# A change to a kernel

A Trainium2 kernel in raw Bass. Each change is traced through the code before it is run; then its result is given, and at the end why.

## The inputs

From the reference program:

~~~python
kernel_name = 'mk_macaron_d1_jaxref_r8_fd63cd'
_drawn_inputs = setup_inputs
def setup_inputs(seed: int=0):
    np.random.seed(seed)
    _w = jnp.asarray
    def _L0_attn_setup():
        import jax, jax.numpy as jnp
        import numpy as np
        B, N, D = (2, 256, 128)
        H, FD, HD = (16, 16, 64)
        ENC = 64
        EPS = 1e-12
        RD = 4.0
        RRD = 2.0
        R2 = float(np.sqrt(2.0))
        def taylor_exp(x):
            x2 = (x[..., :, None] * x[..., None, :]).reshape(*x.shape[:-1], FD * FD) / R2
            return jnp.concatenate([jnp.ones_like(x[..., :1]), x / RRD, x2 / RD], axis=-1)
        key = jax.random.key(seed)
        ks = jax.random.split(key, 7)
        s = 1.0 / np.sqrt(D)
        x = jax.random.normal(ks[0], (B, N, D), dtype=jnp.float32)
        Wq = jax.random.normal(ks[1], (H * FD, D), dtype=jnp.float32) * s
        Wk = jax.random.normal(ks[2], (H * FD, D), dtype=jnp.float32) * s
        Wv = jax.random.normal(ks[3], (H * HD, D), dtype=jnp.float32) * s
        Wk_enc = jax.random.normal(ks[4], (H * FD, D), dtype=jnp.float32) * s
        Wv_enc = jax.random.normal(ks[5], (H * HD, D), dtype=jnp.float32) * s
        Wout = jax.random.normal(ks[6], (D, H * HD), dtype=jnp.float32) * s
        return {'x': x, 'Wq': Wq, 'Wk': Wk, 'Wv': Wv, 'Wk_enc': Wk_enc, 'Wv_enc': Wv_enc, 'Wout': Wout}
    _L0_attn_in = _L0_attn_setup()
    def _L0_ffn_setup():
        import jax, jax.numpy as jnp
        import numpy as np
        from math import ceil
        CAPACITY_FACTOR = 2.0
        MIN_CAPACITY = 4
        key = jax.random.key(seed)
        ks = jax.random.split(key, 4)
        B, S, D, Di, E = (4, 256, 128, 512, 8)
        x = jax.random.normal(ks[0], (B, S, D), dtype=jnp.float32)
        Wr = jax.random.normal(ks[1], (D, E), dtype=jnp.float32) * D ** (-0.5)
        W1 = jax.random.normal(ks[2], (E, D, Di), dtype=jnp.float32) * D ** (-0.5)
        b1 = jnp.zeros((E, Di), dtype=jnp.float32)
        W2 = jax.random.normal(ks[3], (E, Di, D), dtype=jnp.float32) * Di ** (-0.5)
        b2 = jnp.zeros((E, D), dtype=jnp.float32)
        return {'x': x, 'Wr': Wr, 'W1': W1, 'b1': b1, 'W2': W2, 'b2': b2}
    _L0_ffn_in = _L0_ffn_setup()
    _d = {'L0_attn_x': _L0_attn_in['x'], 'L0_attn_Wq': _L0_attn_in['Wq'], 'L0_attn_Wk': _L0_attn_in['Wk'], 'L0_attn_Wv': _L0_attn_in['Wv'], 'L0_attn_Wk_enc': _L0_attn_in['Wk_enc'], 'L0_attn_Wv_enc': _L0_attn_in['Wv_enc'], 'L0_attn_Wout': _L0_attn_in['Wout'], 'L0_ffn_Wr': _L0_ffn_in['Wr'], 'L0_ffn_W1': _L0_ffn_in['W1'], 'L0_ffn_b1': _L0_ffn_in['b1'], 'L0_ffn_W2': _L0_ffn_in['W2'], 'L0_ffn_b2': _L0_ffn_in['b2']}
    _x0 = _d['L0_attn_x']
    _d['L0_attn_x'] = jax.random.normal(jax.random.fold_in(jax.random.key(seed), 1), (16, 256, 128), dtype=_x0.dtype)
    del _x0
    return _d
def setup_inputs(seed=0):
    import zlib
    import numpy as np
    out = dict(_drawn_inputs(seed))
    spreads = {'L0_ffn_b1': (0.0, 0.1), 'L0_ffn_b2': (0.0, 0.1)}
    factors = {}
    for name, (base, spread) in spreads.items():
        noise = np.random.default_rng([zlib.crc32(name.encode()), seed]).standard_normal(out[name].shape)
        drawn = base * np.exp(spread * noise) if base else spread * noise
        out[name] = jnp.asarray(drawn.astype(out[name].dtype))
    for name, factor in factors.items():
        out[name] = (out[name] * factor).astype(out[name].dtype)
    return out
~~~

## The kernel

This version passes the check below. Parts that the changes do not touch are left out, as marked.

~~~python
from contextlib import ExitStack
import concourse.bass as bass
# ... lines 3 to 8 stand in the diff
AX_X = mybir.AxisListType.X
P = 128
B, N, D = 16, 256, 128
T = B * N
C = T // P
E = 8
K = T * 2 // E
HID = 512
HC = HID // P
SL = K // P
ROW = D + E
H, FD, HD = 16, 16, 64
ENC = 64
PAIRS = H // 2
# ... lines 23 to 29 left out
class Steps:
    def __init__(self, engine, sem, start=0):
        self.engine, self.sem, self.n = engine, sem, start
    def done(self, instruction):
        instruction.then_inc(self.sem, 1)
        self.n = self.n + 1
        return self.n
    def after(self, value=None):
        self.engine.wait_ge(self.sem, self.n if value is None else value)
def wait_unless_first(engine, sem, value):
    if not (isinstance(value, int) and value == 0):
        engine.wait_ge(sem, value)
def load_tokens(sp, xt, src, x_in):
# ... lines 43 to 50 stand in the diff
    with ExitStack() as ctx:
        def sem(n):
            return ctx.enter_context(nc.semaphore(f"{name}_{n}"))
        def sb(n, shape, dt=F32):
# ... lines 55 to 62 stand in the diff
            "count": sb("count", [P, 1], BF16), "thr_wide": sb("thr_wide", [P, P]), "thr_row": sb("thr_row", [P, E]),
            "gt": sb("gt", [P, flat], BF16), "eq": sb("eq", [P, flat], BF16), "sel": sb("sel", [P, flat], BF16),
            "before": sb("before", [P, flat], BF16), "need": sb("need", [P, E]), "need2": sb("need2", [P, E]),
# ... lines 66 to 69 left out
            "idx": sb("idx", [P, E * SL], I32), "gather_idx": [sb(f"gather_idx{u}", [P, SL], I32) for u in range(2)],
            "scatter_idx": [sb(f"scatter_idx{u}", [P, SL], I32) for u in range(2)],
            "tok": [sb(f"tok{u}", [P, SL, ROW]) for u in range(2)], "tokT": sb("tokT", [D, K]),
# ... lines 73 to 80 stand in the diff
        xn_pool_ready = sem("xn_pool_ready")
# ... lines 82 to 85 left out
        xnT_ready = sem("xnT_ready")
# ... lines 87 to 104 left out
        onehot_ready = sem("onehot_ready")
# ... lines 106 to 112 stand in the diff
        act_turn = sem("act_turn")
        pool_turn = sem("pool_turn")
        tokT_psum = sem("tokT_psum")
        tokT_ready = sem("tokT_ready")
        hidden_psum = sem("hidden_psum")
        hidden_ready = sem("hidden_ready")
        y_psum = sem("y_psum")
        y_biased = sem("y_biased")
        y_ready = sem("y_ready")
# ... lines 122 to 127 stand in the diff
        scoresT = psum[6][:, 0:2 * P]
        total = psum[5][:, 0:1]
# ... lines 130 to 134 left out
        def _(sp):
# ... lines 136 to 146 stand in the diff
                sp.wait_ge(residual_out, 16)
            sp.wait_ge(scores_ready, 2)
            sp.dma_start(table.rearrange("(c p) r -> p c r", p=P), buf["rows"][:]).then_inc(table_out, 16)
            sp.wait_ge(table_out, 16)
            with sp.Fori(0, E // 2 - 1) as g:
                for u in range(2):
                    sp.wait_ge(hidden_psum, (g * 2 + u) * (2 * HC) + 2 * HC)
                    load_w1(g * 2 + (2 + u), u)
        @block.vector
# ... lines 156 to 169 stand in the diff
            nc.vector.tensor_copy(tmp32[:, 1, :], tmp32[:, 0, :]).then_inc(var_ready, 1)
# ... lines 171 to 175 left out
            own.done(nc.vector.tensor_tensor(tmp32[:, 2, :], tmp32[:, 3, :], buf["std"][:, :], ALU.add))
# ... lines 177 to 250 left out
                return nc.vector.tensor_tensor(buf["before"][:, :], work[:, 0, :], mask[:, :], ALU.subtract)
# ... lines 252 to 280 left out
            def build_list(e):
                own = Steps(dve, dve_step, e * PER_LIST + start)
                hi = buf["hi"][:, bass.ds(e * C, C)].unsqueeze(2).broadcast_to([P, C, P])
                lo = buf["lo"][:, bass.ds(e * C, C)].unsqueeze(2).broadcast_to([P, C, SL])
                own.done(nc.vector.tensor_tensor(buf["lo_hot"][:, :, :], consts["iota_f"][:, 0:SL].unsqueeze(1)
                                                 .broadcast_to([P, C, SL]), lo, ALU.is_equal))
                nc.vector.tensor_tensor(buf["hi_hot"][:, :, :], consts["iota_f"][:, :].unsqueeze(1)
                                        .broadcast_to([P, C, P]), hi, ALU.is_equal).then_inc(onehot_ready, 1)
                own.after()
                nc.vector.tensor_scalar(buf["lo_val"][:, :, 0:SL], buf["lo_hot"][:, :, :], consts["part"][:, 0:1],
                                        None, ALU.mult).then_inc(onehot_ready, 1)
                nc.vector.tensor_tensor(buf["lo_val"][:, :, SL:2 * SL], buf["lo_hot"][:, :, :],
                                        consts["iota_f"][:, 0:C].unsqueeze(2).broadcast_to([P, C, SL]),
                                        ALU.mult).then_inc(onehot_ready, 1)
                dve.wait_ge(list_ready, e + 1)
                own.done(nc.vector.tensor_copy(buf["list"][:, :], list_psum))
                own.after()
                nc.vector.scalar_tensor_tensor(buf["idx"][:, bass.ds(e * SL, SL)], buf["list"][:, SL:2 * SL], float(P),
                                               buf["list"][:, 0:SL], ALU.mult, ALU.add).then_inc(idx_ready, 1)
            def take_tokens(e, u):
                for half in range(2):
                    dve.wait_ge(tokT_psum, e * 2 + half + 1)
                    nc.vector.tensor_copy(buf["tokT"][:, 512 * half:512 * half + 512],
                                          psum[half][:, :]).then_inc(tokT_ready, 1)
                if not isinstance(e, int) or e >= 2:
                    dve.wait_ge(y_ready, e * 2 - 2)
                nc.vector.tensor_scalar(buf["gate"][u][:, :], buf["tok"][u][:, :, bass.ds(e + D, 1)]
# ... lines 308 to 314 stand in the diff
                    slots = slice(4 * half, 4 * half + 4)
                    dve.wait_ge(y_psum, e * 2 + half + 1)
                    y4 = psum[4 + half][:, :].rearrange("p (j d) -> p j d", d=D)
                    bias = weights["b2"][:, bass.ds(e * D, D)].unsqueeze(1).broadcast_to([P, 4, D])
                    nc.vector.tensor_tensor(buf["yb"][:, slots, :], y4, bias, ALU.add).then_inc(y_biased, 1)
                    dve.wait_ge(y_biased, e * 2 + half + 1)
                    if half == 0:
                        if not isinstance(e, int) or e >= 2:
                            dve.wait_ge(scattered, (e - 1) * (16 * SL))
                        dve.wait_ge(gate_ready, e + 1)
                    gate = buf["gate"][u][:, slots].unsqueeze(2).broadcast_to([P, 4, D])
                    nc.vector.tensor_tensor(buf["y"][u][:, slots, :], buf["yb"][:, slots, :], gate,
# ... lines 327 to 349 stand in the diff
                act.wait_ge(xnT_psum, i + 1)
                nc.scalar.copy(xnT[:, 512 * i:512 * i + 512], psum[i % 2][:, :]).then_inc(xnT_ready, 1)
                if i % 4 == 3:
                    act.wait_ge(logitsT_psum, i // 4 + 1)
                    nc.scalar.copy(buf["logitsT"][:, i // 4, :], logitsT[i // 4][:, :]).then_inc(logitsT_ready, 1)
            for half in range(2):
                act.wait_ge(shifted_ready, half + 1)
# ... lines 357 to 365 stand in the diff
                                         ACT.Gelu, bias=weights["b1"][:, bass.ds(e * HC + k, 1)]
                                         ).then_inc(hidden_ready, 1)
            expert(0)
            with act.Fori(1, E) as e:
# ... lines 370 to 384 stand in the diff
                    i = 4 * half + g
                    mm = nc.tensor.matmul(logitsT[half][32 * g:32 * g + 32, :], weights["wr"][:, :],
                                          xnT[:, 512 * i:512 * i + 512], start=True, stop=True)
                mm.then_inc(logitsT_psum, 1)
            def turn_logits(half):
                pe.wait_ge(logitsT_ready, half + 1)
                bank = (psum[7], psum[4])[half]
                for q in range(4):
                    mm = nc.tensor.transpose(bank[:, P * q:P * q + P], buf["logitsT"][:, half, P * q:P * q + P],
# ... lines 394 to 404 left out
                    mm = nc.tensor.transpose(psum[i % 2][:, P * q:P * q + P], buf["rows"][:, QT * i + q, 0:D],
                                             ident[:, :])
# ... lines 407 to 436 left out
            def token_list(e):
                pe.wait_ge(onehot_ready, e * 3 + 3)
                for c in range(C):
                    mm = nc.tensor.matmul(list_psum, buf["hi_hot"][:, c, :], buf["lo_val"][:, c, :],
# ... lines 441 to 469 stand in the diff
                                                  buf["hidden"][:, k, 512 * half + P * q:512 * half + P * q + P],
# ... lines 471 to 487 stand in the diff
            for c in range(QT - 1, C, QT):
# ... lines 489 to 495 stand in the diff
                if not isinstance(e, int) or e >= 2:
# ... lines 497 to 500 left out
                pool.sem_inc(pool_turn, 1)
                for j in range(SL):
# ... lines 503 to 509 stand in the diff
                nc.gpsimd.tensor_copy(buf["scatter_idx"][u][:, :], buf["idx"][:, bass.ds(e * SL, SL)]
                                      ).then_inc(scatter_idx_ready, 1)
                pool.wait_ge(scatter_idx_ready, e + 1)
                wait_unless_first(pool, scattered, e * (16 * SL))
                for half in range(2):
                    pool.wait_ge(y_ready, e * 2 + half + 1)
                    pool.sem_inc(pool_turn, 1)
                    for j in range(4 * half, 4 * half + 4):
                        nc.gpsimd.indirect_dma_start(
                            out=x_acc, out_offset=bass.IndirectOffsetOnAxis(ap=buf["scatter_idx"][u][:, j:j + 1], axis=0),
                            in_=buf["y"][u][:, j, :], in_offset=None, compute_op=ALU.add).then_inc(scattered, 16)
# ... lines 521 to 533 left out
HALVES = 2
ROUNDS = B // HALVES
RT = HALVES * N
TILES = RT // P
KW = N + ENC
ROW_GROUP = 32
NCH = H * FD // P
STEPS = HALVES * PAIRS
LN_STEP, SQRT_STEP, TURN_STEP, QK_STEP = 0, 1, 3, 4
# ... lines 543 to 557 stand in the diff
        q_parts = sb("q_parts", [P, 3, NCH, RT], BF16)
        k_parts = sb("k_parts", [P, 3, NCH, HALVES, KW], BF16)
        rest = [sb(f"rest{u}", [P, RT]) for u in range(2)]
        q_stack = [sb(f"q_stack{a}", [P, H, N], BF16) for a in range(HALVES)]
        k_stack = [sb(f"k_stack{a}", [P, H, KW], BF16) for a in range(HALVES)]
        v = sb("v", [P, TILES, H * HD])
# ... lines 564 to 570 stand in the diff
        x_res_in = [sem(f"x_res_in{a}") for a in range(HALVES)]
# ... lines 572 to 575 left out
        xnT_ready = sem("xnT_ready")
# ... lines 577 to 581 left out
        v_psum = sem("v_psum")
        v_ready = sem("v_ready")
        v_enc_ready = sem("v_enc_ready")
# ... lines 585 to 594 left out
        yT_ready = sem("yT_ready")
        out_psum = sem("out_psum")
        x_new_ready = sem("x_new_ready")
        x_out = sem("x_out")
        dve_step = sem("dve_step")
        dve_turn = sem("dve_turn")
# ... lines 601 to 609 stand in the diff
        def x_round(i):
            return x[bass.ds(i * RT, RT), :].rearrange("(t p) d -> p t d", p=P)
        LATE, EARLY, ENC_KEYS = slice(0, P), slice(P, 3 * P), slice(3 * P, 4 * P)
        MASKED, WHOLE = slice(0, 2 * P), slice(2 * P, 4 * P)
        def qk_tile(j):
            bank = PR[j % 2]
# ... lines 616 to 623 left out
        def _(sp):
# ... lines 625 to 644 left out
            def store_out(i, a):
# ... lines 646 to 652 stand in the diff
                if more:
                    sp.wait_ge(xn_ready, i * TILES + TILES)
                    sp.sem_inc(sp_turn, 1)
# ... lines 656 to 680 left out
        def _(dve):
# ... lines 682 to 731 left out
            def values_enc(i):
                for a in range(HALVES):
                    dve.wait_ge(v_psum, i * (VN + HALVES) + a + 1)
                    for w in range(2):
                        rows = slice(ENC * w, ENC * w + ENC)
                        nc.vector.tensor_copy(v_enc[rows, a, :, HD * w:HD * w + HD],
# ... lines 738 to 747 stand in the diff
                    if more and s == LN_STEP:
# ... lines 749 to 754 stand in the diff
                        invert(i, 0)
                    for a in range(HALVES):
# ... lines 757 to 760 left out
                    values_enc(i + 1)
# ... lines 762 to 767 stand in the diff
            values_enc(0)
# ... lines 769 to 775 left out
        def _(act):
            def square_root(i):
                act.wait_ge(var_ready, i + 1)
# ... lines 779 to 785 stand in the diff
                nc.scalar.copy(tile(0), bank).then_inc(part1_ready, 1)
# ... lines 787 to 792 left out
            def copy_y(i, s):
                act.wait_ge(y_psum, i * STEPS + s + 1)
                nc.scalar.copy(yT[s // PAIRS][:, s % PAIRS, :], Y[s % 2][:, 0:N]).then_inc(y_copied, 1)
            def denominators(i, a):
                act.wait_ge(den_psum, i * 2 + a + 1)
                nc.scalar.activation(den[a][:, :], DEN[:, 0:N], ACT.Identity, bias=Z_EPS).then_inc(den_ready, 1)
# ... lines 799 to 805 stand in the diff
                    square(i, s)
# ... lines 807 to 833 left out
        def _(pe):
            def turn(i):
                pe.wait_ge(xn_ready, i * TILES + TILES)
                for t in range(TILES):
                    mm = nc.tensor.transpose(TR[:, P * t:P * t + P], xn[:, t, :], consts["ident"][:, :])
                mm.then_inc(turned, 1)
            def project(i, j):
                if j >= 2:
# ... lines 842 to 871 stand in the diff
                    pe.wait_ge(stack_in[a], i * (32 * SLOTS) + 32 * SLOTS)
# ... lines 873 to 923 left out
            def round_(i, first, more):
                for s in range(STEPS):
# ... lines 926 to 930 left out
                    if more and s == TURN_STEP:
                        if not first:
                            pe.wait_ge(x_new_ready, i * 2 - 1)
                        turn(i + 1)
                    if more and 0 <= s - QK_STEP < NQK:
                        if s == QK_STEP:
                            pe.wait_ge(xnT_ready, i + 2)
# ... lines 938 to 943 stand in the diff
# ... lines 944 to 950 left out
            pe.wait_ge(xnT_ready, 1)
# ... lines 952 to 964 left out
        def _(pool):
            nc.gpsimd.memset(v_enc[:], 0.0).then_inc(v_enc_clear, 1)
            def spread_z(i, a):
                n = i * 2 + a
                pool.wait_ge(z_ready, n + 1)
                pool.sem_inc(pool_turn, 1)
                for w in range(2):
                    for odd in range(2):
                        row = ROW_GROUP * (2 * odd + w)
                        pool.dma_start(z_dram[w].rearrange("(j o) n -> j o n", o=2)[:, odd, :],
                                     z[a][row:row + PAIRS // 2, :]).then_inc(z_out, 16)
# ... lines 976 to 982 stand in the diff
                pool.wait_ge(z_wide_in, (i * 2 + a) * 32 + 32)
# ... lines 984 to 995 stand in the diff
            return ctx.enter_context(nc.semaphore(f"setup_{n}"))
# ... lines 997 to 1037 left out
            own.done(nc.vector.tensor_copy(consts["part"][:, :], raw["row"][:, :]))
# ... lines 1039 to 1072 left out
def build(nc, x, wq, wk, wv, wke, wve, wout, wr, w1, b1, w2, b2, out):
    with ExitStack() as ctx:
        def sb(name, shape, dt=F32):
            return ctx.enter_context(nc.sbuf_tensor(name, shape, dt))
        psum = [ctx.enter_context(nc.psum_tensor(f"bank{i}", [P, 512], F32)) for i in range(8)]
        consts = {
            "tri_f": sb("tri_f", [P, P]), "ident": sb("ident", [P, P]), "iota_f": sb("iota_f", [P, P], BF16),
            "part": sb("part", [P, 1]), "ones": sb("ones", [P, P], BF16), "bits_i": sb("bits_i", [P, BITS + 1], I32),
            "bits_f": sb("bits_f", [P, BITS]), "restart": sb("restart", [P, C * E]),
            "same_expert": sb("same_expert", [P, P], BF16), "tri": sb("tri", [P, P], BF16),
            "causal": sb("causal", [P, 2 * P]), "sum_rows": sb("sum_rows", [P, PAIRS // 2, ROW_GROUP]),
            "sum_enc_rows": sb("sum_enc_rows", [P, 2, PAIRS // 2, ROW_GROUP])}
        weights = {"wr": sb("wr", [D, ROW_GROUP]), "w1": [sb(f"w1_{u}", [D, HID]) for u in range(2)], "w1_dram": w1,
                   "w2": sb("w2", [P, E * HC * D]), "b2": sb("b2", [P, E * D]), "b1": sb("b1", [P, E * HC])}
        table = nc.dram_tensor("dispatch_table", [T, ROW], F32, kind="Internal").ap()
# ... lines 1088 to 1095 stand in the diff
        with ExitStack() as first:
            def raw_sb(name, shape, dt=F32):
                return first.enter_context(nc.sbuf_tensor(name, shape, dt))
            raw = {
                "ones": raw_sb("raw_ones", [P, P]), "column": raw_sb("raw_column", [P, P], I32),
                "row": raw_sb("raw_row", [P, 1], I32), "shift": raw_sb("raw_shift", [P, BITS], I32),
                "distance": raw_sb("raw_distance", [P, P], I32), "one_i": raw_sb("raw_one_i", [P, BITS], I32),
# ... lines 1103 to 1123 stand in the diff
def kernel(**inputs):
# ... lines 1125 to 1134 left out
    for i, (shape, dtype) in enumerate(_OUTS):
# ... lines 1136 to 1141 left out
~~~

## The check

Each version is built for the chip and then run in the instruction-level simulator with its race detector on. The run must end, and the outputs must be finite and agree with the reference within bounds. A version can fail by a data race, a semaphore race, a deadlock, NaN or inf, wrong values, a read of memory that it has not written, or a refusal by the build. The simulator fills memory that was never written with NaN and refuses most reads of bytes that still belong to an earlier tile.

## Change 1, to the kernel above

~~~diff
--- before.py
+++ after.py
@@ -3,6 +3,7 @@
 from concourse import mybir
 F32 = mybir.dt.float32
 BF16 = mybir.dt.bfloat16
+F32R = mybir.dt.float32r
 I32 = mybir.dt.int32
 ALU = mybir.AluOpType
 ACT = mybir.ActivationFunctionType
@@ -43,8 +44,7 @@
     for i in range(4):
         part = slice(8 * i, 8 * i + 8)
         sp.dma_start(xt[:, part, :], src[:, part, :]).then_inc(x_in[i], 16)
-def ffn_stage(nc, name, consts, weights, psum, x_src, x_acc, table, tokens=None, turn=None):
-    src = x_src.rearrange("(c p) d -> p c d", p=P)
+def ffn_stage(nc, name, consts, weights, psum, x_acc, table, xt, x_in, mv=None, turn=None):
     acc = x_acc.rearrange("(c p) d -> p c d", p=P)
     QT = 4
     ident = consts["ident"]
@@ -55,8 +55,7 @@
             return ctx.enter_context(nc.sbuf_tensor(f"{name}_{n}", shape, dt))
         flat = C * E
         buf = {
-            "rows": sb("rows", [P, C, ROW]), "stats": sb("stats", [P, C, 6]),
-            "mv": sb("mv", [P, C, 2]), "rstd": sb("rstd", [P, C]), "std": sb("std", [P, C]),
+            "rows": sb("rows", [P, C, ROW]), "rstd": sb("rstd", [P, C]), "std": sb("std", [P, C]),
             "tmp32": sb("tmp32", [P, 4, C]), "logitsT": sb("logitsT", [P, 2, 512]), "scores": sb("scores", [P, flat]),
             "work": sb("work", [P, 4, flat]), "sT": sb("sT", [P, flat]), "thr": sb("thr", [P, 1], I32),
             "cand": sb("cand", [P, 1], I32), "take": sb("take", [P, 1], I32), "cmp": sb("cmp", [P, flat]),
@@ -73,8 +72,9 @@
             "hidden": sb("hidden", [P, HC, K]), "yb": sb("yb", [P, SL, D]), "gate": [sb(f"gate{u}", [P, SL]) for u in range(2)],
             "y": [sb(f"y{u}", [P, SL, D]) for u in range(2)]}
         scores, xnT = buf["scores"], buf["hidden"][:, :, :].rearrange("p k t -> p (k t)")
-        stats, mv, rstd, tmp32 = buf["stats"], buf["mv"], buf["rstd"], buf["tmp32"]
-        xt, x_in = tokens or (sb("xt", [P, C, D]), [sem(f"x_in{i}") for i in range(4)])
+        rstd, tmp32 = buf["rstd"], buf["tmp32"]
+        if x_in:
+            stats, mv = sb("stats", [P, C, 6]), sb("mv", [P, C, 2])
         residual_out = sem("residual_out")
         table_out = sem("table_out")
         xn_ready = sem("xn_ready")
@@ -106,7 +106,7 @@
         list_ready = sem("list_ready")
         idx_ready = sem("idx_ready")
         w1_in = [sem("w1_in0"), sem("w1_in1")]
-        gathered = [sem("gathered0"), sem("gathered1")]
+        gathered = [[sem(f"gathered{u}{half}") for half in range(2)] for u in range(2)]
         gather_idx_ready = sem("gather_idx_ready")
         scatter_idx_ready = sem("scatter_idx_ready")
         gate_ready = sem("gate_ready")
@@ -122,6 +122,7 @@
         scattered = sem("scattered")
         weights_turned = sem("weights_turned")
         weights_ready = sem("weights_ready")
+        split_step = sem("split_step")
         block = ctx.enter_context(nc.Block())
         logitsT = psum[2:4]
         logits = [bank[:, :].rearrange("p (q g r) -> p g q r", q=4, g=4)[:, :, :, 0:E] for bank in (psum[7], psum[4])]
@@ -136,11 +137,9 @@
             def load_w1(e, u):
                 sp.dma_start(weights["w1"][u][:, :], weights["w1_dram"][bass.ds(e, 1), :, :]
                              .rearrange("e d h -> d (e h)")).then_inc(w1_in[u], 16)
-            if not tokens:
-                load_tokens(sp, xt, src, x_in)
             for u in range(2):
                 load_w1(u, u)
-            if tokens:
+            if x_in:
                 for i in range(4):
                     sp.wait_ge(x_in[i], 16)
                 sp.dma_start(acc, xt[:]).then_inc(residual_out, 16)
@@ -156,14 +155,15 @@
         def _(dve):
             own = Steps(dve, dve_step)
             rows = buf["rows"]
-            for i in range(4):
-                dve.wait_ge(x_in[i], 16)
-                for c in range(8 * i, 8 * i + 8):
-                    last = own.done(nc.vector.bn_stats(stats[:, c, :], xt[:, c, :]))
-            own.after(last)
-            for c in range(C):
-                last = own.done(nc.vector.bn_aggr(mv[:, c, :], stats[:, c, :]))
-            own.after(last)
+            if x_in:
+                for i in range(4):
+                    dve.wait_ge(x_in[i], 16)
+                    for c in range(8 * i, 8 * i + 8):
+                        last = own.done(nc.vector.bn_stats(stats[:, c, :], xt[:, c, :]))
+                own.after(last)
+                for c in range(C):
+                    last = own.done(nc.vector.bn_aggr(mv[:, c, :], stats[:, c, :]))
+                own.after(last)
             var = mv[:, :, 1]
             own.done(nc.vector.tensor_scalar(tmp32[:, 0, :], var, LN_EPS, None, ALU.add))
             own.after()
@@ -308,7 +308,7 @@
                                         .rearrange("p j o -> p (j o)"), 0.5, None, ALU.mult).then_inc(gate_ready, 1)
             def expert(e, u, lists, takes):
                 if lists:
-                    build_list(e + 2)
+                    build_list(e + lists)
                 if takes:
                     take_tokens(e + 1, 1 - u)
                 for half in range(2):
@@ -327,23 +327,29 @@
                                             ALU.mult).then_inc(y_ready, 1)
             build_list(0)
             build_list(1)
+            build_list(2)
             take_tokens(0, 0)
+            own_split = Steps(dve, split_step)
+            def split_weights(names):
+                for n in names:
+                    whole, (high, low) = turn["whole"][n], turn["parts"][n]
+                    own_split.done(nc.vector.tensor_copy(high[:, :], whole[:, :]))
+                    own_split.after()
+                    own_split.done(nc.vector.tensor_tensor(low[:, :], whole[:, :], high[:, :].bitcast(F32), ALU.subtract))
             dve.wait_ge(weights["b2_in"], 16)
-            expert(0, 0, True, True)
-            expert(1, 1, True, True)
+            expert(0, 0, 3, True)
+            if turn:
+                split_weights(("wq", "wk", "wke"))
+            expert(1, 1, None, True)
+            if turn:
+                split_weights(("wv",))
             with dve.Fori(1, E // 2 - 1) as g:
-                expert(g * 2, 0, True, True)
-                expert(g * 2 + 1, 1, True, True)
-            expert(E - 2, 0, False, True)
-            expert(E - 1, 1, False, False)
+                expert(g * 2, 0, 2, True)
+                expert(g * 2 + 1, 1, 2, True)
+            expert(E - 2, 0, None, True)
+            expert(E - 1, 1, None, False)
         @block.scalar
         def _(act):
-            if turn:
-                for i, (_, destination, column) in enumerate(turn["blocks"]):
-                    if i % 2 == 0:
-                        act.wait_ge(weights_turned, i // 2 + 1)
-                        nc.scalar.copy(destination[:, column:column + 2 * P], psum[i // 2 % 4][:, 0:2 * P]
-                                       ).then_inc(weights_ready, 1)
             act.wait_ge(var_ready, 1)
             nc.scalar.activation(buf["std"][:, :], tmp32[:, 1, :], ACT.Sqrt).then_inc(std_ready, 1)
             for i in range(C // QT):
@@ -357,9 +363,15 @@
                 columns = slice(flat // 2 * half, flat // 2 * half + flat // 2)
                 nc.scalar.activation(buf["work"][:, 1, columns], buf["work"][:, 0, columns], ACT.Exp
                                      ).then_inc(exp_ready, 1)
+            if turn:
+                for i, (_, destination, column) in enumerate(turn["blocks"]):
+                    if i % 2 == 0:
+                        act.wait_ge(weights_turned, i // 2 + 1)
+                        nc.scalar.copy(destination[:, column:column + 2 * P], psum[i // 2 % 4][:, 0:2 * P]
+                                       ).then_inc(weights_ready, 1)
             def expert(e):
                 for n in range(2 * HC):
-                    k, half = n // 2, n % 2
+                    half, k = n // HC, n % HC
                     act.wait_ge(hidden_psum, e * (2 * HC) + (n + 1))
                     act.sem_inc(act_turn, 1)
                     nc.scalar.activation(buf["hidden"][:, k, 512 * half:512 * half + 512], hidden_bank[n % 3][:, :],
@@ -370,15 +382,6 @@
                 expert(e)
         @block.tensor
         def _(pe):
-            if turn:
-                pe.wait_ge(turn["loaded"], turn["loads"] * 16)
-                for i, (source, _, _) in enumerate(turn["blocks"]):
-                    if i >= 8 and i % 2 == 0:
-                        pe.wait_ge(weights_ready, i // 2 - 3)
-                    mm = nc.tensor.transpose(psum[i // 2 % 4][:, P * (i % 2):P * (i % 2) + P], source, ident[:, :])
-                    if i % 2:
-                        mm.then_inc(weights_turned, 1)
-                pe.wait_ge(weights_ready, len(turn["blocks"]) // 2)
             def route(half):
                 pe.wait_ge(xnT_ready, 4 * half + 4)
                 for g in range(4):
@@ -441,29 +444,30 @@
                                           start=(c == 0), stop=(c == C - 1))
                 mm.then_inc(list_ready, 1)
             def turn_tokens(e, u):
-                pe.wait_ge(gathered[u], (e - u) * (8 * SL) + 16 * SL)
                 for half in range(2):
+                    pe.wait_ge(gathered[u][half], (e - u) * (4 * SL) + 8 * SL)
                     for q in range(4):
                         mm = nc.tensor.transpose(psum[half][:, P * q:P * q + P], buf["tok"][u][:, 4 * half + q, 0:D],
                                                  ident[:, :])
                     mm.then_inc(tokT_psum, 1)
             def expert(e, u, lists, turns):
-                pe.wait_ge(tokT_ready, e * 2 + 2)
                 pe.wait_ge(w1_in[u], (e - u) * 8 + 16)
                 for n in range(2 * HC):
-                    k, half = n // 2, n % 2
+                    half, k = n // HC, n % HC
+                    if k == 0:
+                        pe.wait_ge(tokT_ready, e * 2 + half + 1)
                     if n >= 3:
                         pe.wait_ge(hidden_ready, e * (2 * HC) + (n - 2))
                     nc.tensor.matmul(hidden_bank[n % 3][:, :], weights["w1"][u][:, P * k:P * k + P],
                                      buf["tokT"][:, 512 * half:512 * half + 512], start=True,
                                      stop=True).then_inc(hidden_psum, 1)
                 if lists:
-                    token_list(e + 2)
+                    token_list(e + lists)
                 if turns:
                     turn_tokens(e + 1, 1 - u)
-                pe.wait_ge(hidden_ready, e * (2 * HC) + 2 * HC)
                 wait_unless_first(pe, y_biased, e * 2)
                 for half in range(2):
+                    pe.wait_ge(hidden_ready, e * (2 * HC) + HC * (half + 1))
                     for q in range(4):
                         for k in range(HC):
                             mm = nc.tensor.matmul(psum[4 + half][:, P * q:P * q + P],
@@ -471,17 +475,34 @@
                                                   weights["w2"][:, bass.ds(e * HID + k * P, P)],
                                                   start=(k == 0), stop=(k == HC - 1))
                     mm.then_inc(y_psum, 1)
+            def turn_weights(first, last):
+                for i, (source, _, _) in enumerate(turn["blocks"]):
+                    if first <= i < last:
+                        if i >= 8 and i % 2 == 0:
+                            pe.wait_ge(weights_ready, i // 2 - 3)
+                        mm = nc.tensor.transpose(psum[i // 2 % 4][:, P * (i % 2):P * (i % 2) + P], source, ident[:, :])
+                        if i % 2:
+                            mm.then_inc(weights_turned, 1)
+            if turn:
+                pe.wait_ge(turn["loaded"], turn["loads"] * 16)
+                turn_weights(0, 8)
             token_list(0)
+            if turn:
+                turn_weights(8, 24)
             token_list(1)
+            if turn:
+                turn_weights(24, len(turn["blocks"]))
+                pe.wait_ge(weights_ready, len(turn["blocks"]) // 2)
+            token_list(2)
             turn_tokens(0, 0)
             pe.wait_ge(weights["w2_in"], 16)
-            expert(0, 0, True, True)
-            expert(1, 1, True, True)
+            expert(0, 0, 3, True)
+            expert(1, 1, None, True)
             with pe.Fori(1, E // 2 - 1) as g:
-                expert(g * 2, 0, True, True)
-                expert(g * 2 + 1, 1, True, True)
-            expert(E - 2, 0, False, True)
-            expert(E - 1, 1, False, False)
+                expert(g * 2, 0, 2, True)
+                expert(g * 2 + 1, 1, 2, True)
+            expert(E - 2, 0, None, True)
+            expert(E - 1, 1, None, False)
         @block.gpsimd
         def _(pool):
             pool.wait_ge(rstd_ready, 1)
@@ -489,7 +510,7 @@
                 nc.gpsimd.tensor_scalar(buf["rows"][:, c, 0:D], xt[:, c, :], mv[:, c, 0:1], rstd[:, c:c + 1],
                                         ALU.subtract, ALU.mult).then_inc(xn_pool_ready, 1)
             pool.wait_ge(table_out, 16)
-            if tokens:
+            if x_in:
                 pool.wait_ge(residual_out, 16)
             def gather(e, u):
                 pool.wait_ge(idx_ready, e + 1)
@@ -503,7 +524,7 @@
                     nc.gpsimd.indirect_dma_start(
                         out=buf["tok"][u][:, j, :], out_offset=None, in_=table,
                         in_offset=bass.IndirectOffsetOnAxis(ap=buf["gather_idx"][u][:, j:j + 1], axis=0)
-                    ).then_inc(gathered[u], 16)
+                    ).then_inc(gathered[u][2 * j // SL], 16)
             def expert(e, u, gathers):
                 if gathers:
                     gather(e + 2, u)
@@ -543,15 +564,17 @@
 LAG = 2
 INVERT_STEP = PAIRS + 4
 OUT_STEP, RESIDUAL_STEP = (0, 7), (1, 8)
-def attention(nc, psum, consts, wT, x, scratch):
+PART_PAIRS = [(0, 0), (0, 1), (1, 0)]
+def attention(nc, psum, consts, wT, parts, x, x_new, x_new_mv, scratch):
     with ExitStack() as ctx:
         def sem(n):
             return ctx.enter_context(nc.semaphore(f"attn_{n}"))
         def sb(n, shape, dt=F32):
             return ctx.enter_context(nc.sbuf_tensor(f"attn_{n}", shape, dt))
         x_ln, xn, x_res = sb("x_ln", [P, TILES, D]), sb("xn", [P, TILES, D]), sb("x_res", [P, TILES, D])
-        x_new = sb("x_new", [P, TILES, D])
-        xnT = sb("xnT", [D, RT])
+        xnT = [sb(f"xnT_{part}", [D, RT], F32R) for part in ("high", "low")]
+        xnT_enc = sb("xnT_enc", [D, HALVES, ENC])
+        new_stats, new_mv = sb("new_stats", [P, 2, 6]), sb("new_mv", [P, 2, 2])
         stats, mv = sb("stats", [P, TILES, 6]), sb("mv", [P, TILES, 2])
         var, std = sb("var", [P, TILES]), sb("std", [P, TILES])
         ln_tmp, rstd = sb("ln_tmp", [P, 3, TILES]), sb("rstd", [P, TILES])
@@ -564,7 +587,7 @@
         v_enc = sb("v_enc", [P, HALVES, PAIRS, P])
         att = [sb(f"att{u}", [P, 2, 4 * P]) for u in range(4)]
         den, z = ([sb(f"{n}{a}", [P, N]) for a in range(HALVES)] for n in ("den", "z"))
-        z_wide = [sb(f"z_wide{a}", [P, PAIRS * N]) for a in range(HALVES)]
+        z_wide = sb("z_wide", [P, PAIRS * N])
         yT = [sb(f"yT{a}", [P, PAIRS, N]) for a in range(HALVES)]
         q_dram, k_dram, z_dram = scratch
         x_ln_in = sem("x_ln_in")
@@ -601,9 +624,12 @@
         sp_turn = sem("sp_turn")
         pool_turn = sem("pool_turn")
         split_step = sem("split_step")
+        stats_step = sem("stats_step")
+        xnT_high_ready = sem("xnT_high_ready")
         v_enc_clear = sem("v_enc_clear")
         block = ctx.enter_context(nc.Block())
         S, DEN, Y, PR, TR = psum[0:2], psum[2], psum[3:5], psum[5:7], psum[7]
+        VB = [TR, PR[0], PR[1]]
         NQK = 2 * NCH + 1
         LN_STEPS = 2 * TILES + 5
         VN = TILES * 2
@@ -646,7 +672,8 @@
                 n = i * 2 + a
                 sp.wait_ge(x_new_ready, n + 1)
                 sp.sem_inc(sp_turn, 1)
-                sp.dma_start(x_round(i)[:, 2 * a:2 * a + 2, :], x_new[:, 2 * a:2 * a + 2, :]).then_inc(x_out, 16)
+                sp.dma_start(x_round(i)[:, 2 * a:2 * a + 2, :], x_new[:, bass.ds(i * TILES + 2 * a, 2), :]
+                             ).then_inc(x_out, 16)
                 sp.wait_ge(x_out, n * 16 + 16)
                 sp.sem_inc(sp_turn, 1)
             def round_(i, first, more):
@@ -738,10 +765,29 @@
                                               PR[a][rows, :].rearrange("p (g e) -> p g e", e=HD)
                                               ).then_inc(v_enc_ready, 1)
             def residual(i, a):
+                own = Steps(dve, stats_step, (i * 2 + a) * 5)
+                tiles = x_new[:, bass.ds(i * TILES + 2 * a, 2), :]
                 dve.wait_ge(x_res_in[a], i * 16 + 16)
                 dve.wait_ge(out_psum, i * 2 + a + 1)
-                nc.vector.tensor_tensor(x_new[:, 2 * a:2 * a + 2, :], TR[:, 0:2 * D].rearrange("p (t d) -> p t d", d=D),
+                dve.sem_inc(dve_turn, 1)
+                nc.vector.tensor_tensor(tiles, TR[:, 0:2 * D].rearrange("p (t d) -> p t d", d=D),
                                         x_res[:, 2 * a:2 * a + 2, :], ALU.add).then_inc(x_new_ready, 1)
+                dve.wait_ge(x_new_ready, i * 2 + a + 1)
+                dve.sem_inc(dve_turn, 1)
+                for t in range(2):
+                    own.done(nc.vector.bn_stats(new_stats[:, t, :], x_new[:, bass.ds(i * TILES + (2 * a + t), 1), :]
+                                                .rearrange("p o d -> p (o d)")))
+                own.after()
+                dve.sem_inc(dve_turn, 1)
+                for t in range(2):
+                    own.done(nc.vector.bn_aggr(new_mv[:, t, :], new_stats[:, t, :]))
+                own.after()
+                dve.sem_inc(dve_turn, 1)
+                own.done(nc.vector.tensor_copy(x_new_mv[:, bass.ds(i * TILES + 2 * a, 2), :], new_mv[:]))
+            def split_tokens(i):
+                dve.wait_ge(xnT_high_ready, i + 1)
+                nc.vector.tensor_tensor(xnT[1][:, :], TR[:, :], xnT[0][:, :].bitcast(F32), ALU.subtract
+                                        ).then_inc(xnT_ready, 1)
             def round_(i, first, more):
                 for s in range(STEPS):
                     mask(i, s)
@@ -749,6 +795,8 @@
                         layernorm_a(i + 1)
                     if more and s == SQRT_STEP:
                         layernorm_b(i + 1)
+                    if more and s == TURN_STEP:
+                        split_tokens(i + 1)
                     if more and 0 <= s - QK_STEP < NQK:
                         split(i + 1, s - QK_STEP)
                     if s == INVERT_STEP:
@@ -762,6 +810,7 @@
                 invert(i, 1)
             layernorm_a(0)
             layernorm_b(0)
+            split_tokens(0)
             for j in range(NQK):
                 split(0, j)
             dve.wait_ge(v_enc_clear, 1)
@@ -779,7 +828,8 @@
                 nc.scalar.activation(std[:, :], var[:, :], ACT.Sqrt).then_inc(std_ready, 1)
             def turn(i):
                 act.wait_ge(turned, i + 1)
-                nc.scalar.copy(xnT[:, :], TR[:, :]).then_inc(xnT_ready, 1)
+                nc.scalar.copy(xnT_enc[:], TR[:, :].rearrange("d (a n) -> d a n", a=HALVES)[:, :, 0:ENC])
+                nc.scalar.copy(xnT[0][:, :], TR[:, :]).then_inc(xnT_high_ready, 1)
             def first_part(i, j):
                 tile, bank = qk_tile(j)
                 act.wait_ge(qk_psum, i * NQK + j + 1)
@@ -799,7 +849,7 @@
             def values(i):
                 for m in range(VN):
                     act.wait_ge(v_psum, i * (VN + HALVES) + HALVES + m + 1)
-                    nc.scalar.copy(v[:, m // 2, 512 * (m % 2):512 * (m % 2) + 512], PR[m % 2][:, :]
+                    nc.scalar.copy(v[:, m // 2, 512 * (m % 2):512 * (m % 2) + 512], VB[m % 3][:, :]
                                    ).then_inc(v_ready, 1)
             def round_(i, first, more):
                 for s in range(STEPS):
@@ -842,30 +892,35 @@
                     pe.wait_ge(parts_ready, i * NQK + j - 1)
                 bank = PR[j % 2]
                 if j < 2 * NCH:
-                    w, c = ("wq", "wk")[j // NCH], j % NCH
-                    mm = nc.tensor.matmul(bank[:, :], wT[w][:, P * c:P * c + P], xnT[:, :], start=True, stop=True)
+                    w, c = parts[("wq", "wk")[j // NCH]], j % NCH
+                    for m, (k, l) in enumerate(PART_PAIRS):
+                        mm = nc.tensor.matmul(bank[:, :], w[k][:, P * c:P * c + P], xnT[l][:, :], start=(m == 0),
+                                              stop=(m == 2))
                 else:
-                    enc = xnT[:, :].rearrange("d (a n) -> d a n", a=HALVES)[:, :, 0:ENC]
+                    enc = [x[:, :].rearrange("d (a n) -> d a n", a=HALVES)[:, :, 0:ENC] for x in xnT]
                     for c in range(NCH):
-                        mm = nc.tensor.matmul(bank[:, P * c:P * c + P], wT["wke"][:, P * c:P * c + P], enc,
-                                              start=True, stop=True)
+                        for m, (k, l) in enumerate(PART_PAIRS):
+                            mm = nc.tensor.matmul(bank[:, P * c:P * c + P], parts["wke"][k][:, P * c:P * c + P],
+                                                  enc[l], start=(m == 0), stop=(m == 2))
                 mm.then_inc(qk_psum, 1)
             def values_of_encoder(i):
                 heads = wT["wve"][:, :].rearrange("d (g w e) -> d w g e", w=2, e=HD)
                 for a in range(HALVES):
                     for w in range(2):
-                        mm = nc.tensor.matmul(PR[a][ENC * w:ENC * w + ENC, :], xnT[:, N * a:N * a + ENC],
+                        mm = nc.tensor.matmul(PR[a][ENC * w:ENC * w + ENC, :], xnT_enc[:, a, :],
                                               heads[:, w], start=True, stop=True)
                     mm.then_inc(v_psum, 1)
             def values(i):
                 for m in range(VN):
                     t, w = m // 2, m % 2
-                    if t == 0:
-                        pe.wait_ge(v_enc_ready, i * (2 * HALVES) + 2 * w + 2)
-                    else:
-                        pe.wait_ge(v_ready, i * VN + m - 1)
-                    nc.tensor.matmul(PR[m % 2][:, :], xnT[:, P * t:P * t + P], wT["wv"][:, 512 * w:512 * w + 512],
-                                     start=True, stop=True).then_inc(v_psum, 1)
+                    if 1 <= m < 3:
+                        pe.wait_ge(v_enc_ready, i * (2 * HALVES) + 2 * m)
+                    elif m >= 3:
+                        pe.wait_ge(v_ready, i * VN + m - 2)
+                    for n, (k, l) in enumerate(PART_PAIRS):
+                        mm = nc.tensor.matmul(VB[m % 3][:, :], xnT[k][:, P * t:P * t + P],
+                                              parts["wv"][l][:, 512 * w:512 * w + 512], start=(n == 0), stop=(n == 2))
+                    mm.then_inc(v_psum, 1)
             def scores(i, s):
                 a, p = s // PAIRS, s % PAIRS
                 if p == 0:
@@ -938,6 +993,8 @@
                         project(i + 1, s - QK_STEP)
                     for a in range(HALVES):
                         if s == OUT_STEP[a] and not first:
+                            if a == 0:
+                                pe.wait_ge(v_ready, i * VN + VN - 1)
                             project_out(i - 1, a)
                 weighted(i, STEPS - 2)
                 if more:
@@ -976,7 +1033,7 @@
                 pool.wait_ge(z_out, n * 64 + 64)
                 pool.sem_inc(pool_turn, 1)
                 for w in range(2):
-                    pool.dma_start(z_wide[a][HD * w:HD * w + HD, :],
+                    pool.dma_start(z_wide[HD * w:HD * w + HD, :],
                                  z_dram[w].rearrange("p n -> (p n)").unsqueeze(0).broadcast_to([HD, PAIRS * N])
                                  ).then_inc(z_wide_in, 16)
             def scale(i, a):
@@ -984,12 +1041,13 @@
                 pool.wait_ge(y_copied, i * STEPS + PAIRS * (a + 1))
                 for w in range(2):
                     part = yT[a][:, PAIRS // 2 * w:PAIRS // 2 * w + PAIRS // 2, :].rearrange("p g n -> p (g n)")
-                    nc.gpsimd.tensor_tensor(part, part, z_wide[a][:, PAIRS // 2 * N * w:PAIRS // 2 * N * (w + 1)],
+                    nc.gpsimd.tensor_tensor(part, part, z_wide[:, PAIRS // 2 * N * w:PAIRS // 2 * N * (w + 1)],
                                             ALU.mult).then_inc(yT_ready, 1)
             with pool.Fori(0, ROUNDS) as i:
                 for a in range(HALVES):
                     spread_z(i, a)
                     scale(i, a)
+                    pool.wait_ge(yT_ready, i * 4 + 2 * a + 2)
 def make_constants(nc, consts, raw, psum, weights, stage, inputs, tokens, turn):
     with ExitStack() as ctx:
         def sem(n):
@@ -1088,8 +1146,9 @@
         q_dram = nc.dram_tensor("q_parts_dram", [3, NCH, P, RT], BF16, kind="Internal").ap()
         k_dram = nc.dram_tensor("k_parts_dram", [3, NCH, P, HALVES * KW], BF16, kind="Internal").ap()
         z_dram = nc.dram_tensor("z_dram", [2, PAIRS, N], F32, kind="Internal").ap()
-        wT = {"wq": sb("wqT", [D, H * FD]), "wk": sb("wkT", [D, H * FD]), "wke": sb("wkeT", [D, H * FD]),
-              "wv": sb("wvT", [D, H * HD]), "wve": sb("wveT", [D, H * HD]), "wout": sb("woutT", [P, PAIRS * D])}
+        wT = {"wve": sb("wveT", [D, H * HD]), "wout": sb("woutT", [P, PAIRS * D])}
+        parts = {n: [sb(f"{n}T_{part}", [D, width], F32R) for part in ("high", "low")]
+                 for n, width in (("wq", H * FD), ("wk", H * FD), ("wke", H * FD), ("wv", H * HD))}
         weights.update({n: ctx.enter_context(nc.semaphore(n)) for n in ("wr_in", "w2_in", "b2_in")})
         x_flat = x.rearrange("b n d -> (b n) d")
         out_flat = out.rearrange("b n d -> (b n) d")
@@ -1103,21 +1162,23 @@
                 "phase": raw_sb("raw_phase", [P, P], I32)}
             tokens = (raw_sb("first_tokens", [P, C, D]),
                       [first.enter_context(nc.semaphore(f"first_tokens_in{i}")) for i in range(4)])
-            turn = {"sources": [], "blocks": [], "loaded": first.enter_context(nc.semaphore("attn_weights_in"))}
+            whole = {n: raw_sb(f"{n}T", [D, parts[n][0].shape[1]]) for n in parts}
+            turn = {"whole": whole, "parts": parts, "sources": [], "blocks": [], "loaded": first.enter_context(nc.semaphore("attn_weights_in"))}
             for n, w in (("wq", wq), ("wk", wk), ("wke", wke), ("wv", wv), ("wve", wve)):
                 tiles = w.shape[0] // P
                 rows = raw_sb(f"{n}_rows", [P, tiles, D])
                 turn["sources"].append((rows[:], w.rearrange("(c p) d -> p c d", p=P)))
-                turn["blocks"] += [(rows[:, i, :], wT[n], P * i) for i in range(tiles)]
+                turn["blocks"] += [(rows[:, i, :], {**wT, **whole}[n], P * i) for i in range(tiles)]
             rows = raw_sb("wout_rows", [D, H * HD])
             turn["sources"].append((rows[:, :], wout))
             turn["blocks"] += [(rows[:, P * i:P * i + P], wT["wout"], P * i) for i in range(PAIRS)]
             turn["loads"] = len(turn["sources"])
             make_constants(nc, consts, raw, psum, weights, {"b1": raw_sb("b1_rows", [E * HC, P])},
                            {"x": x_flat, "wr": wr, "w1": w1, "b1": b1, "w2": w2, "b2": b2}, tokens, turn)
-            ffn_stage(nc, "ffn1", consts, weights, psum, x_flat, out_flat, table, tokens, turn)
-        attention(nc, psum, consts, wT, out_flat, (q_dram, k_dram, z_dram))
-        ffn_stage(nc, "ffn2", consts, weights, psum, out_flat, out_flat, table)
+            ffn_stage(nc, "ffn1", consts, weights, psum, out_flat, table, tokens[0], tokens[1], turn=turn)
+        x_new, x_new_mv = sb("x_new", [P, C, D]), sb("x_new_mv", [P, C, 2])
+        attention(nc, psum, consts, wT, parts, out_flat, x_new, x_new_mv, (q_dram, k_dram, z_dram))
+        ffn_stage(nc, "ffn2", consts, weights, psum, out_flat, table, x_new, None, mv=x_new_mv)
 _INS = ['L0_attn_x', 'L0_attn_Wq', 'L0_attn_Wk', 'L0_attn_Wv', 'L0_attn_Wk_enc', 'L0_attn_Wv_enc', 'L0_attn_Wout',
         'L0_ffn_Wr', 'L0_ffn_W1', 'L0_ffn_b1', 'L0_ffn_W2', 'L0_ffn_b2']
 _OUTS = [((16, 256, 128), 'float32')]
~~~

### Trace

1. The diff, hunk by hunk.
 - `F32R` is added.
 - `ffn_stage` takes `xt`, `x_in` and `mv`; `stats`/`mv` exist only `if x_in`, and the second token load goes.
 - `gathered` becomes four semaphores; `split_step` is new.
 - DVE: bn work is conditional, `build_list(2)` joins the prologue, and expert 0 builds list 3. `split_weights` fills `parts`.
 - ACT and PE: the weight transposes through banks 0-3 move later. Hidden order becomes half-major, with finer `tokT_ready`/`hidden_ready` waits.
 - Attention: `xnT` becomes two F32R parts plus `xnT_enc`. `x_new` covers all 32 tiles, `x_new_mv` and `stats_step` are new, and there is one `z_wide`. `values` rotates over `VB`, and `project` does three products.
 - `build`: `parts`, `whole`, `x_new` and `x_new_mv` are allocated.

2. Lists. DVE and PE both handle 0, 1, 2, then expert 0 handles 3 and expert 1 none. `Fori(1, 3)` runs g = 1, 2, so experts 2..5 handle 4..7. Each list is made once, in order, so `e * PER_LIST + start`, `onehot_ready` at `e * 3 + 3` and `list_ready` at `e + 1` keep their meaning. Pool's expert 1 gathers list 3 (`idx_ready` 4), which DVE expert 0 supplies. Expert 2 gathers list 4, built in DVE expert 2 after PE's hidden matmuls; those need only tokens of expert 2. No cycle.

3. Gathers. `2 * j // SL` gives 0 for j = 0..3 and 1 for j = 4..7, so 4 DMAs add 64 per half. PE waits `(e - u) * 32 + 64`: e = 0 gives 64, e = 2 gives 128, e = 7 (u = 1) gives 256. Each is the full total, as the Trainium skill's DMA page demands for landed data. The gate column of all eight slots is read after the second `tokT_psum`, behind both waits.

4. Half-major hidden. At n = 0 PE waits `tokT_ready` e*2+1, at n = 4 e*2+2. Bank reuse: n = 3 waits e*8+1. The next expert's n = 0..2 come after the half 1 wait e*8+8. Y half 0 reads `hidden[:, k, 0:512]` for k = 0..3, the first four activations, and waits e*8+4. ACT uses the same `half, k`. `turn_tokens(e + 1)` overwrites banks 0 and 1 after the e*2+2 wait. Closed.

5. Moved weight turning. The blocks number 2+2+2+8+8+8 = 30, so 15 copies. Block 8 waits `weights_ready` 1 and block 28 waits 11, both right for four banks. Are banks 0-3 free? `route(1)` waits `xnT_ready` 8, so the token banks are copied, and `turn_logits(1)` waits `logitsT_ready` 2, freeing banks 2 and 3. What PE and DVE use between there and `token_list(0)`, and where `list_psum` and `hidden_bank` lie, is in left-out lines; `total` is bank 5 and `scoresT` bank 6. ACT copies after its two Exp calls, which need nothing from the new transposes, so PE and ACT cannot block each other. `turn_tokens(0, 0)` follows the wait for 15.

6. `split_weights` has no wait on `weights_ready`. Who orders its reads of `whole`? PE passes `wait_ge(weights_ready, 15)` before `token_list(2)`, whose `list_ready` DVE awaits in `build_list(2)`. Ordered by that chain. Each copy into `high` is awaited before `low` subtracts it. All four names get both parts before the block ends.

7. F32R operands. Every `parts`/`xnT` product has F32R on both sides; `PART_PAIRS` gives hh, hl, lh, omitting only low times low. The subtraction in `split_tokens` has one PSUM input, `TR`. The value product has index k on tokens and l on weights, also complete. Each three-matmul group starts at m = 0 and stops at m = 2. In the encoder case the c = 1 start clears bits of a finished group, harmless by the PSUM page. The encoder values use plain fp32 `xnT_enc`. The Trainium skill does not state the F32R mantissa width; the high/low form compensates whatever the write rounds away.

8. TR readers on a turn. ACT makes `xnT_enc`, then `xnT[0]`, which raises `xnT_high_ready`. DVE waits for it, reads TR and raises `xnT_ready`. ACT and DVE reads of bank 7 are thus apart. `xnT_enc` has no increment of its own, but ScalarE's queue is strict FIFO in the skill's engine notes, and the later copy's signal stands behind it. PE waits `xnT_ready` i+2 at step 4, before `project_out` at step 7 rewrites TR. DVE blocks at step 3 after `mask(i, 3)`; PE's turn at step 3 needs `x_new_ready` i*2-1, given by the residual at step 1. No cycle.

9. `VB` rotation. m = 0, 3, 6 use TR; 1, 4, 7 PR[0]; 2, 5 PR[1]. m = 1 waits `v_enc_ready` 4i+2, m = 2 waits 4i+4, m = 3 waits `v_ready` 8i+1, m = 7 waits 8i+5. All match the copy three back. m = 0 has no wait: is TR's last reader finished? For round 0 it is the turn, covered by `xnT_ready` 1. From the end of round 1 on it is residual(i-1, 1) at step 8, with DVE masks of steps 9 onward behind it, and `residual` waits for its own `x_new_ready`. PE's later weighted steps consume masks, though their exact waits are left out.

10. After `values`, m = 6 leaves TR to ACT. `project_out(i-1, 0)` at step 0 waits `v_ready` 8i+7, exactly that copy. In round 0 no `project_out` runs; the next TR write is `turn(1)` at step 3. By then attention output for step 1 needs ACT squares. If those follow `values(0)` on ACT, the copy is complete; that order is in left-out lines.

11. `residual` counts 2 + 2 + 1 = 5, matching the start `(i * 2 + a) * 5`. `bn_stats` follows the `x_new_ready` wait. The next call's first `own.after()` covers the old copy of `new_mv` before `bn_aggr` rewrites it. Slots i*4+2a reach 30 and 31 in round 7, so all 32 tiles of `x_new` and `x_new_mv` are written in `(c p)` order before the second stage reads them. The final copy ends with no wait by another engine, so it rests on the block boundary.

12. `z_wide`. Scaling adds 2 per half, and Pool waits 4i+2a+2 before the next spread. The two broadcasts cannot overwrite values still read.

13. Space in attention, per partition. Locals: 6 + 4.5 + 6 + 7.5 + 4 + 16 + 20 + 16 + 8 + 16 + 4 + 8 + 16 = 132 KiB. Constants are about 6, weights 24.3, `wT` and `parts` 22, `x_new` 16.25. That is about 201 KiB with small tiles, against about 208 usable. The first stage gains 14 KiB but holds no `x_new`, and its tiles are near 180. Both fit.

14. Weighing. No printed wait or count fails. The riskiest new access is the unguarded m = 0 matmul into TR, closed by `xnT_ready` at first and later by the mask chain behind `residual`. The remaining doubts are the hidden bank assignments at `turn_weights(0, 8)` and the F32R rounding. The forecast is a pass.

Verdict before the run: it passes the check (chance of passing: 81 in 100).

### Result

The version passed the check.

## Why change 1 passed

A near version failed with a data race:

~~~text
RaceCondition: Single-core race (core 0)
WRITE(attn_z_wide) without proper synchronization with prior op READ(attn_z_wide) which is Pool instruction #174, but this WRITE is only synchronized with Pool instructions through #167. The current op is SDMA packets on SWDGE queue 0 (qPoolDynamic) engines 0,1,2,3,4,5,6,7,8,9,10,11,12,13,14,15 (#138 on engine 0).
Prior Instruction I-5220 :  PL TensorTensor wait:S[attn_y_copied]>=R[Pool_tmp_5217] out=[dt.float32@attn_yT0_set:[[2048, 128], [1, 1024]]] in=[dt.float32@attn_yT0_set:[[2048, 128], [1, 1024]], dt.float32@attn_z_wide_set:[[2048, 128], [1, 1024]]] op=AluOpType.mult  update:S[attn_yT_ready]++1
[cut]
~~~

From that version to this one (the hunks that bear on the fault; 6 others are left out):

~~~diff
--- before.py
+++ after.py
@@ -1046,4 +1048,5 @@
                     spread_z(i, a)
                     scale(i, a)
+                    pool.wait_ge(yT_ready, i * 4 + 2 * a + 2)
 def make_constants(nc, consts, raw, psum, weights, stage, inputs, tokens, turn):
     with ExitStack() as ctx:
~~~

The place most easily broken is the single `z_wide`. Before the change, `z_wide[a]` gave each half its own buffer; now `spread_z` for the next half writes by DMA the same bytes that the two `tensor_tensor` multiplies of `scale` have just read.

The line that keeps it right is `pool.wait_ge(yT_ready, i * 4 + 2 * a + 2)`. Each `scale` call adds 2 to `yT_ready`, so the wait asks for 2, 4, 6, 8 and so on: both multiplies of that half complete before the next broadcast is issued.

The near version lacks that line. Its message names exactly this pair: a WRITE of `attn_z_wide` by SDMA on `qPoolDynamic` against the READ by a Pool TensorTensor that updates `attn_yT_ready`, Pool instruction #174, with the write synchronized only through #167. The deciding rule, taken from the message, is that Pool's issue order does not order a multiply's read before a later DMA's write; a wait or an explicit drain must, here the wait on the multiply's semaphore. The GPSIMD skill page agrees that completion gates only whatever waits on the instruction's semaphore.

Six other hunks also differ from the near version and are not shown; the message names only the `z_wide` write and the multiply's read.

The trace in hindsight. Step 12 decided it: it names the `yT_ready` wait and counts 4i+2a+2 correctly, though step 14 ranked the TR matmul as riskier.

Step 10 holds in the printed lines: with `first` true the `OUT_STEP` branch is skipped, so after m = 6 of `values(0)` the next printed TR write is `turn(1)`.

Steps 5, 9, 10 and 13 lean on left-out lines (`list_psum`, `hidden_bank`, mask waits, the ACT order, small tiles); step 11 rests on the block boundary. The pass settles those doubts for the simulator and build, and the F32R rounding for the check; the chip was not run.

To carry over. When two alternating buffers that a Pool instruction reads and a Pool-issued DMA fills are merged into one, check that a wait, at the full count, or an explicit drain shows Pool that the reads are complete before it issues the refill.
